# A change to a kernel

A Trainium2 kernel in raw Bass. Each change is traced through the code before it is run; then its result is given, and at the end why.

## The inputs

From the reference program:

~~~python
kernel_name = 'mk_recurrent_d2_jaxref_r8_859c8b'
~~~

The reference program's inputs, by name, type and shape:

~~~text
L0_attn_x: float32 [2, 1024, 256]
L0_attn_Wqk: float32 [256, 256]
L0_attn_bqk: float32 [256]
L0_attn_Wv: float32 [256, 256]
L0_attn_bv: float32 [256]
L0_attn_Wu: float32 [256, 256]
L0_attn_bu: float32 [256]
L0_attn_Wo: float32 [256, 256]
L0_attn_bo: float32 [256]
L0_attn_ln_g: float32 [256]
L0_attn_ln_b: float32 [256]
L0_ffn_norm_w: float32 [256]
L0_ffn_gate_w: float32 [32, 256]
L0_ffn_w13: float32 [32, 256, 256]
L0_ffn_w2: float32 [32, 128, 256]
L0_ffn_shared_gate_w: float32 [256, 128]
L0_ffn_shared_up_w: float32 [256, 128]
L0_ffn_shared_down_w: float32 [128, 256]
L1_attn_W_xproj: float32 [160, 256]
L1_attn_W_dt: float32 [256, 128]
L1_attn_b_dt: float32 [256]
L1_attn_A_log: float32 [256, 16]
L1_attn_D_param: float32 [256]
L1_ffn_sw1: float32 [341, 256]
L1_ffn_sw2: float32 [256, 341]
L1_ffn_sw3: float32 [341, 256]
L1_ffn_ew1: float32 [8, 341, 256]
L1_ffn_ew2: float32 [8, 256, 341]
L1_ffn_ew3: float32 [8, 341, 256]
L1_ffn_wr: float32 [8, 256]
~~~

## The kernel

This version passes the check below. Parts that the changes do not touch are left out, as marked.

~~~python
from contextlib import ExitStack
import concourse.bass as bass
from concourse import mybir
F32 = mybir.dt.float32
BF16 = mybir.dt.bfloat16
I32 = mybir.dt.int32
U32 = mybir.dt.uint32
ALU = mybir.AluOpType
ACT = mybir.ActivationFunctionType
AX_X = mybir.AxisListType.X
P = 128
D = 256
KD = D // P
BATCH, SEQ = 2, 1024
TOK = BATCH * SEQ
NT = TOK // P
HEAD = 16
E0, K0 = 32, 4
CAP0 = 2 * TOK * K0 // E0
I0 = 128
E1, K1 = 8, 2
H1 = D * 4 // 3
HB = -(-H1 // 3)
H1P = 3 * HB
N_STATE = 16
RANK = 128
EPS_LN = 1e-5
EPS_RMS = 1e-6
DROPPED = float(1 << 20)
def routed_tiles(experts, choices, multiple):
    n = (TOK * choices + experts * (P - 1)) // P
    return -(-n // multiple) * multiple
UNROLL = 4
# ... lines 34 to 36 left out
TILES1 = NT + R1
# ... lines 38 to 43 left out
BLOCKS_BK = [(b, k) for b in range(BATCH) for k in range(KD)]
UNITS = N_STATE * BATCH * KD
def later(t, k):
    assert isinstance(t, int) or t.min_val >= k, (t.min_val, k)
    return not isinstance(t, int) or t >= k
def pipeline(eng, n, unroll, *stages, pause=None):
    peel = 1 if min(lead for lead, _ in stages) >= 0 else 2
    def step(i, c):
        for lead, f in stages:
            if not isinstance(i, int) or 0 <= i + lead < n:
                f(i + lead, (c + lead) % unroll)
    for i in range(-max(lead for lead, _ in stages), peel * unroll):
        step(i, i)
    last = n - unroll
    cut = pause[0] // unroll if pause else peel
    for lo, hi in ((peel, cut), (cut, last // unroll)):
        if hi > lo:
            with eng.Fori(lo, hi, 1) as block:
                for c in range(unroll):
                    step(block * unroll + c, c)
        if pause and lo == peel:
            pause[1]()
    for i in range(last, n - min(lead for lead, _ in stages)):
        step(i, i)
def two_layers(nc, x, w_qvu, b_qvu, w_o, rows4, gate0, moe0, moe1, w_xproj, w_dt, per_channel, wr, out):
    rows0 = rows1 = nc.dram_tensor("rows", [TILES0 * P, D], F32, kind="Internal").ap()
    outs0 = nc.dram_tensor("outs0", [TILES0 * P, D], F32, kind="Internal").ap()
    outs1 = nc.dram_tensor("outs1", [TILES1 * P, D], F32, kind="Internal").ap()
    with ExitStack() as ctx:
        def sb(name, shape, dt=F32):
            return ctx.enter_context(nc.sbuf_tensor(name, shape, dt))
        def sem(name):
            return ctx.enter_context(nc.semaphore(name))
        class Area:
            def __init__(self, tensor, at=0):
                self.tensor, self.at = tensor, at
# ... lines 80 to 93 left out
        W = sb("W", [P, SLOTS0 * WIDTH0])
        X = sb("X", [P, NT, D])
        AR_H = sb("AR_H", [P, NT * D])
        AR_T = sb("AR_T", [P, NT * D])
        AR_U = sb("AR_U", [P, NT * D])
        R = sb("R", [P, 6144])
        H = AR_H[:, :].rearrange("p (t d) -> p t d", t=NT)
        U = AR_U[:, :].rearrange("p (t d) -> p t d", t=NT)
        XT = AR_T[:, :].rearrange("p (k n) -> p k n", k=KD)
        DELTA = AR_H[:, :].rearrange("p (k n) -> p k n", k=KD)
        DU = AR_U[:, :].rearrange("p (k n) -> p k n", k=KD)
        MB_SIZE = 1024 + 512 + 2 * H1P + 2 * 3 * P + 1024
        MB = Area(sb("MB", [P, MB_SIZE]))
        ROWS = MB.take(4, D)
        ROWS_T = MB.take(2, D)
        HID = MB.take(2, H1P)
        HID_T = MB.take(2, 3 * P)
        OUTS = MB.take(4, D)
        MC = Area(MB.tensor)
        DIAG = MC.take(2, K0 * P)
        BASE = MC.take(2, D)
# ... lines 115 to 121 left out
        CO_SIZE = 1266
        CO = Area(sb("CO", [P, CO_SIZE]))
        IDENT = CO.take(P)
        HALF = CO.take(P)
        BLOCKS = CO.take(P)
        BELOW = CO.take(P, dt=BF16)
        ONES = CO.take(P, dt=BF16)
        PICK = CO.take(2 * N_STATE, dt=BF16)
        IOTA_E = CO.take(E0)
        IOTA_P = CO.take(1)
        EXPERT = CO.take(1)
        STEPS = CO.take(NT)
        WEIGHT = CO.take(NT, K0)
        SLOT_IN = CO.take(K0, NT, dt=I32)
        SLOT_OUT = CO.take(K0, NT, dt=I32)
        W_AT = CO.take(TILES0 + 4, dt=I32)
        STAT = CO.take(4, 6)
        AGGR = CO.take(4, 2)
        MEAN_VAR = CO.take(NT, 2)
        RSTD = CO.take(NT)
        TOTAL = CO.take(NT)
        RRMS = CO.take(NT)
        A_NEG = CO.take(KD, N_STATE)
        B_DT = CO.take(KD)
        D_SKIP = CO.take(KD)
        VARS = CO.take(4)
        ROOTS = CO.take(4)
        PRODS = CO.take(4)
        EPS_COL = CO.take(1)
        assert CO.at <= CO_SIZE
        RA = Area(R)
        W_QVU = RA.take(KD, 3 * D)
        W_O = RA.take(KD, D)
        GATE0 = RA.take(KD, E0)
        B_QVU = RA.take(3 * D)
        ROW4 = RA.take(4, D)
        B_O, LN_G, LN_B, NORM_W = (ROW4[:, i, :] for i in range(4))
        TOP = RA.take(NT, 8)
        TOP_ID = RA.take(NT, 8, dt=U32)
        TOP_IDF = RA.take(NT, 8)
        SMALL = RA.take(5, E0)
        assert RA.at <= 6144
        RC = Area(R)
        GOT = RC.take(4, K0 + 1, D)
        TANH = RC.take(2, D)
        XT1_S = RC.take(2, D)
        assert RC.at <= 6144
        RS = Area(R)
        C_SB = RS.take(2, SEQ)
        DA = RS.take(2, SEQ)
        Z = RS.take(2, SEQ)
        RD = Area(R)
        DELTA_R = RD.take(TOK)
        BC = RD.take(TOK)
        assert RD.at <= 6144
        WA = Area(W, LATE0 * WIDTH0)
        Q_S = WA.take(2, D)
        V_S = WA.take(2, D)
        QT_S = WA.take(2, D)
        Z_S = WA.take(2, D)
        ZT_S = WA.take(2, D)
        KV = WA.take(BATCH * KD, P)
        assert WA.at <= SLOTS0 * WIDTH0
        MA = Area(MB.tensor)
        XT_S = MA.take(2, D)
        PRE = MA.take(2, 3 * D)
        ELU = MA.take(2, D)
        TH = MA.take(2, 2 * D)
# ... lines 190 to 192 left out
        WM = Area(W, RT0)
        STATS_X = WM.take(NT, 6)
        VARS_X = WM.take(2, NT)
        ROOTS_X = WM.take(2, NT)
        PRODS_X = WM.take(2, NT)
        WN = Area(W, LATE0 * WIDTH0)
        XN_S = WN.take(4, D)
        H_S = WN.take(4, D)
        HT_S = WN.take(4, D)
        assert WN.at <= SLOTS0 * WIDTH0
        WB = Area(W, SLOTS1 * WIDTH1)
        XN1 = WB.take(NT, D)
        W_DT = WB.take(D)
        W_XP = WB.take(KD, RANK + 96)
        WR = WB.take(KD, E1)
        BC3 = WB.take(TOK, dt=BF16)
        assert WB.at <= SLOTS0 * WIDTH0
        WC = Area(W)
        GOT1 = WC.take(NT, K1 + 1, D)
        GATED1 = WC.take(NT, D)
        TAIL = UNITS - TILES1
        SUM_LAG = 2
        PS = ctx.enter_context(nc.psum_tensor("PS", [P, 8, 512], F32))
        MIX_BANKS = ({"rows": (0, 5), "up": (1, 2), "hid": 3, "outs": (4, 6)},
                     {"rows": (0, 0), "up": (1, 1), "hid": 3, "outs": (4, 4)})
        TABLE_BANK = 7
        O_BANKS = (0, 1, 6, 7)
        SUM_BANK = 2
        Y_BANKS = (0, 5, 6, 7)
        SUM1_BANK = 1
        C_BANK, B_BANK = 5, 6
# ... lines 224 to 232 left out
            def __init__(self, n):
                self.diff, self.exps = sem(f"diff{n}"), sem(f"exps{n}")
                self.mask, self.ranks = sem(f"mask{n}"), sem(f"ranks{n}")
                self.slots, self.experts = sem(f"slots{n}"), sem(f"experts{n}")
                self.expert, self.row = sem(f"expert{n}"), sem(f"row{n}")
                self.scattered = sem(f"scattered{n}")
        r0, r1 = Routing(0), Routing(1)
# ... lines 240 to 259 left out
        m0, m1 = Mixture(0), Mixture(1)
# ... lines 261 to 279 left out
        xz_ready, dr_ready, bc3_ready = sem("xz_ready"), sem("dr_ready"), sem("bc3_ready")
        y_started = sem("y_started")
        dl_psum, dl_exp, dl_max, dl_ln, du_ready = sem("dl_psum"), sem("dl_exp"), sem("dl_max"), sem("dl_ln"), sem("du_ready")
        a_exp, a_ready, act_step = sem("a_exp"), sem("a_ready"), sem("act_step")
        c_spread, b_spread, c_copied, da_ready = sem("c_spread"), sem("b_spread"), sem("c_copied"), sem("da_ready")
# ... lines 285 to 287 left out
        def tiles_of(dram, t, n):
            return dram[bass.ds(t * P, n * P), :].rearrange("(j p) d -> p j d", p=P)
        def sums_and_y(first, on_sum, on_y):
            y = 0
            for t in range(first, NT):
                on_sum(t)
                while y <= t and y < 2 * (t - first) + 2:
                    on_y(y)
                    y += 1
            for t in range(y, NT):
                on_y(t)
        @block.sync
        def _(sp):
# ... lines 301 to 317 left out
                def load(t, c):
                    if later(t, 4):
                        sp.wait_ge(m.turned, t - 2)
                    sp.dma_start(ROWS[:, c:c + 2, :], tiles_of(rows, t, 2)).then_inc(m.loaded[c // 2], 16)
                def store(t, c):
                    sp.wait_ge(m.outs, t + 2)
                    sp.dma_start(tiles_of(outs, t, 2), OUTS[:, c:c + 2, :]).then_inc(m.stored[c // 2], 16)
# ... lines 325 to 330 left out
                def four_tiles(b):
                    store(4 * b - 4, 0)
                    load(4 * b + 4, 0)
                    store(4 * b - 2, 2)
                    load(4 * b + 6, 2)
# ... lines 336 to 342 left out
            def combine(c, outs, between):
                for i in range(4):
                    sp.dma_start(GOT[:, i, 0, :], outs[i * P:(i + 1) * P, :]).then_inc(c.shared[i], 16)
                with sp.Fori(1, NT // 4, 1) as b:
                    between(b)
                    for i in range(4):
                        sp.wait_ge(c.acc, 4 * b + (i - 3))
                        sp.dma_start(GOT[:, i, 0, :], outs[bass.ds((4 * b + i) * P, P), :]).then_inc(c.shared[i], 16)
            def load_w1(slot):
                at = bass.ds(slot * WIDTH1, WIDTH1)
                sp.dma_start(W[:, at], moe1[:, at]).then_inc(w1_loaded, 16)
            def first0():
                sp.wait_ge(h_stored, 16)
            def routed0():
                sp.wait_ge(zero_filled, 16 * R0 // 4)
                sp.wait_ge(r0.scattered, 16 * NT * K0)
                sp.wait_ge(h_stored, 16)
            def late_w0():
                sp.dma_start(W[:, LATE0 * WIDTH0:], moe0[:, LATE0 * WIDTH0:]).then_inc(w0_late, 16)
# ... lines 362 to 371 left out
            def two_w1(b):
                load_w1(2 * b - 2)
                load_w1(2 * b - 1)
# ... lines 375 to 379 left out
            def first1():
                sp.wait_ge(xn1_stored, 16)
            def routed1():
                sp.wait_ge(r1.scattered, 16 * NT * K1)
            run_mixture(m1, rows1, outs1, TILES1, first1, routed1, lambda: None)
            for i in range(2):
                sp.wait_ge(m1.stored[i], 4 * TILES1)
            sp.dma_start(GOT1[:, :, 0, :], tiles_of(outs1, 0, NT)).then_inc(c1.shared[0], 16)
            for g in range(4):
# ... lines 389 to 391 left out
        def pair(u, c):
            return (u - c) // 4 * 2 + c // 2
        def add_y(eng, half, u, c):
            if c % 2 != half:
                return
            eng.wait_ge(hc_ready, u + 1)
            if not later(u, 4):
                eng.wait_ge(y_started, c + 1)
            else:
                eng.wait_ge(y_added[half], pair(u, c))
            y = XT[:, half, (c // 2) * SEQ:(c // 2 + 1) * SEQ]
            eng.tensor_tensor(y, y, Z[:, half, :], ALU.add).then_inc(y_added[half], 1)
        @block.gpsimd
        def _(pool):
# ... lines 406 to 436 left out
            def keep_h(t, c):
                pool.wait_ge(h_ready, t + 1)
                pool.wait_ge(consts_ready, 1)
                pool.tensor_copy(H[:, bass.ds(t, 1), :], H_S[:, c:c + 1, :]).then_inc(rows_copied, 1)
            pipeline(pool, NT, 4, (0, keep_h))
            def scatter(src, rows, choices, tiles, done):
                for t in range(NT):
                    for k in range(choices):
                        pool.indirect_dma_start(
                            out=rows, out_offset=bass.IndirectOffsetOnAxis(ap=SLOT_IN[:, k, t:t + 1], axis=0),
                            in_=src[:, t, :], in_offset=None,
                            bounds_check=tiles * P - 1, oob_is_err=False).then_inc(done, 16)
# ... lines 449 to 452 left out
            def gather(c, outs, choices):
                for t in range(NT):
                    i = t % 4
                    if t >= 4:
                        pool.wait_ge(c.acc, t - 3)
                    for k in range(choices):
                        pool.indirect_dma_start(
                            out=GOT[:, i, 1 + k, :], out_offset=None, in_=outs,
                            in_offset=bass.IndirectOffsetOnAxis(ap=SLOT_OUT[:, k, t:t + 1], axis=0)).then_inc(c.got[i], 16)
            for i in range(2):
                pool.wait_ge(m0.stored[i], 4 * TILES0)
            gather(c0, outs0, K0)
            pool.wait_ge(r1.slots, 1)
            pool.wait_ge(c0.xn, NT)
            scatter(XN1, rows1, K1, TILES1, r1.scattered)
            def times_c(u, c):
                pool.wait_ge(scanned, u + 1)
                pool.wait_ge(c_copied, u + 2 - c % 2)
                pool.tensor_tensor(Z[:, c % 2, :], Z[:, c % 2, :], C_SB[:, c // 2, :], ALU.mult).then_inc(hc_ready, 1)
            pipeline(pool, TILES1, 4, (0, times_c), (0, lambda u, c: add_y(pool, 1, u, c)))
            def gather1(t):
                if t >= 4:
                    pool.wait_ge(c1.acc, t - 3)
                for k in range(K1):
                    pool.indirect_dma_start(
                        out=GOT1[:, t, 1 + k, :], out_offset=None, in_=outs1,
                        in_offset=bass.IndirectOffsetOnAxis(ap=SLOT_OUT[:, k, t:t + 1], axis=0)).then_inc(c1.got[t % 4], 16)
            for v in range(TAIL):
                times_c(TILES1 + v, (TILES1 + v) % 4)
                if v == 0:
                    for i in range(2):
                        pool.wait_ge(m1.stored[i], 4 * TILES1)
                gather1(v)
            for t in range(TAIL, NT):
                gather1(t)
        def mixture_outs(eng, m):
            bank = MIX_BANKS[m is m1]
            def copy_outs(t, c):
                eng.wait_ge(m.down, t + 1)
                if later(t, 4):
                    eng.wait_ge(m.stored[c // 2], 4 * t - 4 * c)
                src = PS[:, bank["outs"][c % 2], 0:D]
                copy = eng.tensor_copy(OUTS[:, c, :], src) if m is m0 else eng.copy(OUTS[:, c, :], src)
                copy.then_inc(m.outs, 1)
            return copy_outs
        def mixture_scalar(act, m, hidden, blocks, part):
            bank = MIX_BANKS[m is m1]
            def copy_rows_t(t, c):
                act.wait_ge(m.turned, t + 1)
                if later(t, 2):
                    act.wait_ge(m.hidden, t - 1)
                act.copy(ROWS_T[:, c % 2, :], PS[:, bank["rows"][c % 2], 0:D]).then_inc(m.rows_t, 1)
            def tanh(t, c):
                act.wait_ge(m.hidden, t + 1)
                if later(t, 2):
                    act.wait_ge(m.hid_turned, t - 1)
                act.activation(HID[:, c % 2, 0:hidden], PS[:, bank["up"][c % 2], 0:hidden], ACT.Tanh,
                               scale=0.5).then_inc(m.tanh, 1)
            def copy_hid_t(t, c):
                act.wait_ge(m.hid_turned, t + 1)
                if later(t, 2):
                    act.wait_ge(m.down, t - 1)
                act.copy(HID_T[0:part, c % 2, 0:blocks * P], PS[0:part, bank["hid"], 0:blocks * P]).then_inc(m.hid_t, 1)
            return copy_rows_t, tanh, copy_hid_t
        @block.scalar
        def _(act):
            def save_t(t, c):
                act.wait_ge(turned0, t + 1)
                if later(t, 4):
                    act.wait_ge(logits0, t - 3)
                act.copy(HT_S[:, c, :], PS[:, c, D:2 * D])
                act.copy(XT[:, :, bass.ds(t * P, P)],
                         PS[:, c, 0:D].rearrange("p (k n) -> p k n", k=KD)).then_inc(evac0, 1)
            pipeline(act, NT, 4, (0, save_t))
            def softmax(r, top, choices):
                act.wait_ge(r.diff, 1)
                act.activation(WEIGHT[:, :, 0:choices], WEIGHT[:, :, 0:choices], ACT.Exp).then_inc(r.exps, 1)
# ... lines 530 to 532 left out
            def stage_xt(t, c):
                c = c % 2
                act.wait_ge(evac0, NT)
                if later(t, 2):
                    act.wait_ge(qvu_ready, t - 1)
                act.copy(XT_S[:, c, :].rearrange("p (k n) -> p k n", k=KD),
                         XT[:, :, bass.ds(t * P, P)]).then_inc(xt_staged, 1)
            def tables(t, c):
                c = c % 2
                act.wait_ge(pre_ready, t + 1)
                if later(t, 2):
                    act.wait_ge(qv_ready, t - 1)
                act.activation(TH[:, c, :], PRE[:, c, D:3 * D], ACT.Tanh, scale=0.5)
                act.activation(ELU[:, c, :], ELU[:, c, :], ACT.Exp).then_inc(th_ready, 1)
            def save_qt(t, c):
                c = c % 2
                act.wait_ge(evac0, NT)
                act.wait_ge(q_turned, t + 1)
                act.wait_ge(xt_staged, t + 1)
                act.copy(XT[:, :, bass.ds(t * P, P)],
                         PS[:, 6 + c, 0:D].rearrange("p (k n) -> p k n", k=KD)).then_inc(qt_saved, 1)
            pipeline(act, NT, 4, (3, stage_xt), (0, save_qt), (2, tables))
            def stage_qt(t, c):
                if later(t, 2):
                    act.wait_ge(o_ready, t - 1)
                act.wait_ge(qt_saved, NT)
                act.copy(QT_S[:, c % 2, :].rearrange("p (k n) -> p k n", k=KD),
                         XT[:, :, bass.ds(t * P, P)]).then_inc(qt_staged, 1)
            def copy_zt(t, c):
                act.wait_ge(z_turned, t + 1)
                if later(t, 2):
                    act.wait_ge(wo_done, t - 1)
                act.copy(ZT_S[:, c % 2, :], PS[:, 2 + c % 2, 0:D]).then_inc(zt_ready, 1)
            def deviation(t, c):
                act.wait_ge(o_stats, t + 1)
                act.activation(STAT[:, 2 + c % 2, 2:3], STAT[:, 2 + c % 2, 1:2], ACT.Sqrt, bias=EPS_COL).then_inc(o_dev, 1)
            pipeline(act, NT, 4, (3, stage_qt), (1, deviation), (0, copy_zt))
            rows_t, tanh, hid_t = mixture_scalar(act, m0, I0, 1, P)
            pipeline(act, TILES0, UNROLL, (2, rows_t), (1, tanh), (0, hid_t))
            def tanh_acc(cm, t, c):
                act.wait_ge(cm.acc, t + 1)
                if later(t, 2):
                    act.wait_ge(cm.x, t - 1)
                act.activation(TANH[:, c % 2, :], PS[:, SUM_BANK + c, 0:D], ACT.Tanh, scale=0.5).then_inc(cm.tanh, 1)
            def diagonals(cm, m, t, i, choices, tiles):
                act.wait_ge(consts_ready, 1)
                if later(t, 2):
                    act.wait_ge(cm.acc, t - 1)
                else:
                    act.wait_ge(m.turned, tiles)
                for k in range(choices):
                    last = act.activation(DIAG[:, i, k * P:(k + 1) * P], IDENT, ACT.Copy, scale=WEIGHT[:, t, k:k + 1])
                last.then_inc(cm.diag, 1)
            def save_xt1(t, i):
                act.wait_ge(c0.turned, t + 1)
                if later(t, 2):
                    act.wait_ge(c0.logits, t - 1)
                act.copy(XT1_S[:, i, :], PS[:, i, 0:D])
                act.copy(XT[:, :, bass.ds(t * P, P)],
                         PS[:, i, 0:D].rearrange("p (k n) -> p k n", k=KD)).then_inc(c0.xt, 1)
            pipeline(act, NT, 4, (2, lambda t, c: diagonals(c0, m0, t, c % 2, K0, TILES0)),
                     (0, lambda t, c: tanh_acc(c0, t, c)), (-4, lambda t, c: save_xt1(t, c % 2)))
            act.wait_ge(small1_loaded, 96)
            act.activation(A_NEG, A_NEG, ACT.Exp).then_inc(a_exp, 1)
            for j in range(4):
                if j == 2:
                    softmax(r1, TOP1, K1)
                act.wait_ge(xz_ready, j + 1)
                act.copy(DELTA_R[:, 512 * j:512 * j + 512], PS[:, j % 2, :])
                act.copy(BC[0:96, 512 * j:512 * j + 512], PS[0:96, 2 + j % 2, :]).then_inc(dr_ready, 1)
            for n in range(8):
                k, j = n // 4, n % 4
                act.wait_ge(dl_max, n + 1)
                part = DU[:, k, 512 * j:512 * j + 512]
                act.activation(part, PS[:, j, :], ACT.Abs, bias=B_DT[:, k:k + 1]).then_inc(act_step, 1)
                act.wait_ge(act_step, n + 1)
                act.activation(part, part, ACT.Exp, scale=-1.0).then_inc(dl_exp, 1)
            act.wait_ge(dl_exp, 8)
            for b, k in BLOCKS_BK:
                part = DU[:, k, b * SEQ:(b + 1) * SEQ]
                act.activation(part, part, ACT.Ln, bias=1.0).then_inc(dl_ln, 1)
            def copy_c(u, c):
                act.wait_ge(c_spread, u + 1)
                if later(u, 4):
                    act.wait_ge(hc_ready, u - c % 2 - 2)
                h = 512 * (c % 2)
                act.copy(C_SB[:, c // 2, h:h + 512], PS[:, C_BANK, :]).then_inc(c_copied, 1)
            def decay(u, c):
                act.wait_ge(a_ready, 1)
                act.wait_ge(du_ready, c + 1)
                if later(u, 2):
                    act.wait_ge(scanned, u - 1)
                n = (u - c) // 4
                act.activation(DA[:, c % 2, :], DELTA[:, c % 2, (c // 2) * SEQ:(c // 2 + 1) * SEQ], ACT.Exp,
                               scale=A_NEG[:, c % 2, bass.ds(n, 1)]).then_inc(da_ready, 1)
                if not later(u, 4):
                    y = XT[:, c % 2, (c // 2) * SEQ:(c // 2 + 1) * SEQ]
                    act.activation(y, y, ACT.Copy, scale=D_SKIP[:, c % 2:c % 2 + 1]).then_inc(y_started, 1)
            rows_t, tanh, hid_t = mixture_scalar(act, m1, H1P, 3, HB)
            copy_outs = mixture_outs(act, m1)
            pipeline(act, TILES1, UNROLL, (2, rows_t), (1, decay), (1, tanh), (0, hid_t), (2, copy_c), (-1, copy_outs))
            def tanh1(t):
                act.wait_ge(c1.acc, t + 1)
                act.activation(GATED1[:, t, :], PS[:, SUM1_BANK + t % 4, 0:D], ACT.Tanh, scale=0.5).then_inc(c1.tanh, 1)
            diagonals(c1, m1, 0, 0, K1, TILES1)
            for v in range(NT + SUM_LAG):
                if v < TAIL:
                    copy_c(TILES1 + v, (TILES1 + v) % 4)
                    decay(TILES1 + v, (TILES1 + v) % 4)
                t = v - SUM_LAG
                if t >= 0:
                    if t + 1 < NT:
                        diagonals(c1, m1, t + 1, (t + 1) % 2, K1, TILES1)
                    tanh1(t)
        def mixture_vector(dve, m, up, scale_cols):
            bank = MIX_BANKS[m is m1]
            def gate(t, c):
                dve.wait_ge(m.tanh, t + 1)
                hid = HID[:, c % 2, 0:scale_cols]
                dve.scalar_tensor_tensor(out=hid, in0=hid, scalar=1.0, in1=PS[:, bank["up"][c % 2], 0:scale_cols],
                                         op0=ALU.add, op1=ALU.mult).then_inc(m.half, 1)
                dve.wait_ge(m.half, t + 1)
                dve.tensor_tensor(hid, hid, up(c), ALU.mult).then_inc(m.gated, 1)
            return gate
        @block.vector
        def _(dve):
            steps = [0]
            def link(ins):
                steps[0] += 1
                ins.then_inc(v_step, 1)
                dve.wait_ge(v_step, steps[0])
            def chain(sem, start):
                n = [0]
                def then(ins):
                    n[0] += 1
                    ins.then_inc(sem, 1)
                    dve.wait_ge(consts_ready, 1)
                    dve.wait_ge(sem, start + n[0])
                return then, n
            def rsqrt(then, y, v, tmp):
                then(dve.tensor_scalar(y.bitcast(I32), v.bitcast(I32), 1, None, ALU.logical_shift_right))
                then(dve.tensor_scalar(y.bitcast(I32), y.bitcast(I32), -1.0, float(0x5f3759df), ALU.mult, ALU.add))
                for _ in range(3):
                    then(dve.tensor_tensor(tmp, y, y, ALU.mult))
                    then(dve.tensor_tensor(tmp, tmp, v, ALU.mult))
                    then(dve.tensor_scalar(tmp, tmp, -0.5, 1.5, ALU.mult, ALU.add))
                    then(dve.tensor_tensor(y, y, tmp, ALU.mult))
            def move(out, src):
                return dve.tensor_scalar(out, src, 1.0, None, ALU.mult)
            for t in range(NT):
                if t % 4 == 0:
# ... lines 684 to 698 left out
            def rows_xn(t, c):
                if later(t, 4):
                    dve.wait_ge(turned0, t - 3)
                dve.tensor_scalar(XN_S[:, c, :], X[:, t, :], MEAN_VAR[:, t, 0:1], RSTD[:, bass.ds(t, 1)],
                                  ALU.subtract, ALU.mult).then_inc(xn_s_done, 1)
            def rows_h(t, c):
                if later(t, 4):
                    dve.wait_ge(rows_copied, t - 3)
                dve.wait_ge(xn_s_done, t + 1)
                dve.scalar_tensor_tensor(out=H_S[:, c, :], in0=XN_S[:, c, :], scalar=RRMS[:, bass.ds(t, 1)],
                                         in1=NORM_W, op0=ALU.mult, op1=ALU.mult).then_inc(h_ready, 1)
            pipeline(dve, NT, 4, (1, rows_xn), (0, rows_h))
            def maps(area, experts, choices):
                a = Area(*area)
                chosen = a.take(choices, NT, experts)
                slot = a.take(NT, experts)
                cut = a.take(NT, experts)
                mask = cut.rearrange("p t e -> p (t e)")[:, 0:NT * experts // 2].bitcast(BF16)
                return chosen, slot, cut, mask
# ... lines 718 to 741 left out
            def place(r, experts, choices, cap, small, area, rank, count, width):
# ... lines 743 to 791 left out
                dve.tensor_scalar(EXPERT, at, float(width), None, ALU.mult).then_inc(r.expert, 1)
            def table(r, routed):
                dve.wait_ge(r.row, 1)
                dve.tensor_copy(W_AT[0:1, 1 + NT:1 + NT + routed], PS[0:1, TABLE_BANK, 0:routed]).then_inc(r.experts, 1)
# ... lines 796 to 801 left out
            def bias_qvu(t, c):
                dve.wait_ge(qvu_ready, t + 1)
                if later(t, 2):
                    dve.wait_ge(qv_ready, t - 1)
                for lo, hi, bank in ((0, 2 * D, 0), (2 * D, 3 * D, 1)):
                    last = dve.tensor_tensor(PRE[:, c, lo:hi], PS[:, 2 * c + bank, 0:hi - lo], B_QVU[:, lo:hi], ALU.add)
                last.then_inc(pre_done, 1)
                dve.wait_ge(pre_done, t + 1)
                dve.tensor_scalar(ELU[:, c, :], PRE[:, c, 0:D], 0.0, None, ALU.min).then_inc(pre_ready, 1)
# ... lines 811 to 824 left out
            def keep_heads(b):
                dve.wait_ge(kv_added, (b + 1) * NT // BATCH)
                for k in range(KD):
                    last = dve.tensor_tensor(KV[:, b * KD + k, :], PS[:, 4 + k, 0:P], BLOCKS, ALU.mult)
                last.then_inc(kv_ready, 1)
# ... lines 830 to 833 left out
            def centre(t, c):
                dve.wait_ge(o_dev, t + 1)
                dve.reciprocal(STAT[:, 2 + c % 2, 2:3], STAT[:, 2 + c % 2, 2:3]).then_inc(z_step, 1)
                if later(t, 2):
                    dve.wait_ge(z_turned, t - 1)
                dve.scalar_tensor_tensor(out=Z_S[:, c % 2, :], in0=PS[:, O_BANKS[c], 0:D], scalar=STAT[:, 2 + c % 2, 0:1],
                                         in1=LN_G, op0=ALU.subtract, op1=ALU.mult).then_inc(z_step, 1)
            def sums_o(t, c):
                dve.wait_ge(o_ready, t + 1)
                dve.bn_stats(STAT[:, c % 2, :], PS[:, O_BANKS[c], 0:D]).then_inc(o_sums, 1)
            def scale(t, c):
                dve.wait_ge(z_step, 3 * t + 2)
                dve.scalar_tensor_tensor(out=Z_S[:, c % 2, :], in0=Z_S[:, c % 2, :], scalar=STAT[:, 2 + c % 2, 2:3],
                                         in1=LN_B, op0=ALU.mult, op1=ALU.add).then_inc(z_step, 1)
            def stats_o(t, c):
                dve.wait_ge(consts_ready, 1)
                dve.wait_ge(o_sums, t + 1)
                dve.bn_aggr(STAT[:, 2 + c % 2, 0:2], STAT[:, c % 2, :]).then_inc(o_stats, 1)
            def times_u(t, c):
                dve.wait_ge(z_step, 3 * t + 3)
                dve.scalar_tensor_tensor(out=Z_S[:, c % 2, :], in0=Z_S[:, c % 2, :], scalar=0.5, in1=U[:, t, :],
                                         op0=ALU.mult, op1=ALU.mult).then_inc(z_ready, 1)
            def make_s(t, c):
                dve.wait_ge(wo_done, t + 1)
                dve.wait_ge(z_ready, t + 1)
                dve.tensor_tensor(U[:, t, :], PS[:, 4 + c % 2, 0:D], B_O, ALU.add).then_inc(s_ready, 1)
# ... lines 860 to 866 left out
            def base0(t, c):
                if later(t, 2):
                    dve.wait_ge(c0.acc, t - 1)
                else:
                    dve.wait_ge(m0.turned, TILES0)
                    dve.wait_ge(m0.hidden, TILES0)
                dve.tensor_scalar(BASE[:, c % 2, :], X[:, t, :], MEAN_VAR[:, t, 0:1], RSTD[:, bass.ds(t, 1)],
                                  ALU.subtract, ALU.mult).then_inc(xn_again, 1)
                dve.wait_ge(c0.shared[c], 4 * t - 4 * c + 16)
                dve.wait_ge(xn_again, t + 1)
                dve.scalar_tensor_tensor(out=BASE[:, c % 2, :], in0=GOT[:, c, 0, :], scalar=0.5, in1=BASE[:, c % 2, :],
                                         op0=ALU.mult, op1=ALU.add).then_inc(c0.base, 1)
            def new_x(cm, t, c, s):
                i = c % 2
                dve.wait_ge(cm.tanh, t + 1)
                dve.scalar_tensor_tensor(out=TANH[:, i, :], in0=TANH[:, i, :], scalar=1.0, in1=PS[:, SUM_BANK + c, 0:D],
                                         op0=ALU.add, op1=ALU.mult).then_inc(gated, 1)
                dve.wait_ge(gated, t + 1)
                s(t, c).then_inc(sg_done, 1)
                dve.wait_ge(sg_done, t + 1)
                dve.scalar_tensor_tensor(out=X[:, t, :], in0=TANH[:, i, :], scalar=0.5, in1=X[:, t, :],
                                         op0=ALU.mult, op1=ALU.add).then_inc(cm.x, 1)
            xn1_made, n1, n1_sums = sem("xn1_made"), sem("n1"), sem("n1_sums")
            GROUP_STEPS = 1 + 1 + 14 + 1
            def norm1(t, i):
# ... lines 892 to 910 left out
                for j in range(4):
                    u = first + j
                    if later(u, 4):
                        dve.wait_ge(c0.turned, u - 3)
                    else:
                        dve.wait_ge(m0.down, TILES0)
                        dve.wait_ge(m0.stored[0], 4 * TILES0)
# ... lines 918 to 920 left out
                    move(XN1[:, u, :], XN1_S[:, j, :]).then_inc(c0.xn, 1)
            pipeline(dve, NT, 4, (2, base0),
                     (0, lambda t, c: new_x(c0, t, c, lambda t, c: dve.tensor_tensor(
                         TANH[:, c % 2, :], TANH[:, c % 2, :], U[:, t, :], ALU.mult))),
                     (0, norm1))
            dve.wait_ge(a_exp, 1)
            dve.tensor_scalar(A_NEG, A_NEG, -1.0, None, ALU.mult).then_inc(a_ready, 1)
            choose(r1, PS[:, 7, :], c0.logits, E1, K1, TOP1, TOP1_ID, TOP1_IDF, (MB.tensor, RT1))
            place(r1, E1, K1, TOK, SMALL1, (MB.tensor, RT1), PS[:, 6, 0:NT * E1], PS[:, 5, 0:E1], WIDTH1)
            def positive_part(n):
                k, j = n // 4, n % 4
                dve.wait_ge(dl_psum, n + 1)
                dve.tensor_scalar(DELTA[:, k, 512 * j:512 * j + 512], PS[:, j, :], B_DT[:, k:k + 1], 0.0,
                                  ALU.add, ALU.max).then_inc(dl_max, 1)
            def bc_part(q):
                parts = slice(0, 96 - 32 * q)
                if q == 0:
                    dve.wait_ge(dr_ready, 4)
                else:
                    link(dve.tensor_tensor(BC[parts, :], BC[parts, :], BC3[parts, :], ALU.subtract))
                rounded = dve.tensor_copy(BC3[parts, :], BC[parts, :])
                if q < 2:
                    link(rounded)
                else:
                    rounded.then_inc(bc3_ready, 1)
            for n in range(4):
                positive_part(n)
            bc_part(0)
            positive_part(4)
            positive_part(5)
            bc_part(1)
            positive_part(6)
            positive_part(7)
            bc_part(2)
            table(r1, R1)
            for n, (b, k) in enumerate(BLOCKS_BK):
                dve.wait_ge(dl_ln, n + 1)
                part = slice(b * SEQ, (b + 1) * SEQ)
                link(dve.tensor_tensor(DELTA[:, k, part], DELTA[:, k, part], DU[:, k, part], ALU.add))
                dve.tensor_tensor(DU[:, k, part], DELTA[:, k, part], XT[:, k, part], ALU.mult).then_inc(du_ready, 1)
            def input_b(u, c):
                dve.wait_ge(du_ready, c + 1)
                dve.wait_ge(b_spread, u + 2 - c % 2)
                if later(u, 2):
                    dve.wait_ge(y_added[c % 2], pair(u, c))
                lo = (c // 2) * SEQ
                dve.tensor_tensor(Z[:, c % 2, :].rearrange("p (a b) -> p a b", a=2),
                                  DU[:, c % 2, lo:lo + SEQ].rearrange("p (a b) -> p a b", a=2),
                                  PS[:, B_BANK:B_BANK + 2, :], ALU.mult).then_inc(bu_ready, 1)
            def scan(u, c):
                dve.wait_ge(da_ready, u + 1)
                dve.wait_ge(bu_ready, u + 1)
                dve.tensor_tensor_scan(Z[:, c % 2, :], DA[:, c % 2, :], Z[:, c % 2, :], 0.0,
                                       ALU.mult, ALU.add).then_inc(scanned, 1)
            gate = mixture_vector(dve, m1, lambda c: PS[:, 2, 0:H1P], H1P)
            pipeline(dve, TILES1, UNROLL, (-2, lambda u, c: add_y(dve, 0, u, c)), (0, input_b), (0, scan), (1, gate))
            def gate1(t):
                dve.wait_ge(c1.tanh, t + 1)
                dve.scalar_tensor_tensor(out=GATED1[:, t, :], in0=GATED1[:, t, :], scalar=1.0,
                                         in1=PS[:, SUM1_BANK + t % 4, 0:D], op0=ALU.add, op1=ALU.mult).then_inc(gated, 1)
            def x_out(t):
                dve.wait_ge(c1.y_rows, t + 1)
                dve.wait_ge(gated, NT + t + 1)
                dve.tensor_tensor(GATED1[:, t, :], GATED1[:, t, :], PS[:, Y_BANKS[t % 4], 0:D], ALU.mult).then_inc(sg_done, 1)
                dve.wait_ge(sg_done, NT + t + 1)
                dve.scalar_tensor_tensor(out=X[:, t, :], in0=GATED1[:, t, :], scalar=0.5, in1=X[:, t, :],
                                         op0=ALU.mult, op1=ALU.add).then_inc(c1.x, 1)
            for v in range(TAIL + 2):
                u = TILES1 + v
                if v >= 2:
                    add_y(dve, u % 2, u - 2, (u - 2) % 4)
                if v < TAIL:
                    input_b(u, u % 4)
                    scan(u, u % 4)
                if v > SUM_LAG:
                    gate1(v - SUM_LAG - 1)
            sums_and_y(TAIL + 2 - SUM_LAG - 1, gate1, x_out)
        def mixture_tensor(pe, m, hidden, blocks, part, width, banks):
            bank = MIX_BANKS[m is m1]
            two = 2 if m is m0 else 1
            def turn(t, c):
                pe.wait_ge(m.loaded[c // 2], 4 * t - 4 * c + 16)
                if later(t, two):
                    pe.wait_ge(m.rows_t, t + 1 - two)
                for k in range(KD):
                    last = pe.transpose(PS[:, bank["rows"][c % 2], k * P:(k + 1) * P], ROWS[:, c, k * P:(k + 1) * P], IDENT)
                last.then_inc(m.turned, 1)
            slots = SLOTS0 if m is m0 else SLOTS1
            at = {}
            def load(first, n):
                return nc.values_load_multi_w_load_instructions(
                    W_AT[0:1, bass.ds(first + 1, n)], engines=[mybir.EngineType.PE], min_val=0,
                    max_val=(slots - 1) * width, skip_runtime_bounds_check_because="VectorE keeps the table in range")[1]
            def table(t, c):
                if not isinstance(t, int) and c == 0:
                    at.clear()
                    for j, value in enumerate(load(t - 1, UNROLL + 2)):
                        at[j - 1] = value
            def offset(t, step):
                if not isinstance(t, int):
                    return at[step]
                if t not in at:
                    n = min(UNROLL, (TILES0 if m is m0 else TILES1) - t)
                    for j, value in enumerate(load(t, n)):
                        at[t + j] = value
                return at[t]
            def up(t, c):
                e = offset(t, c or UNROLL)
                pe.wait_ge(m.rows_t, t + 1)
                if m is m0:
                    if later(t, 2):
                        pe.wait_ge(m.gated, t - 1)
                    for k in range(KD):
                        last = pe.matmul(PS[:, 1 + c % 2, 0:2 * hidden], ROWS_T[:, c % 2, k * P:(k + 1) * P],
                                         W[:, bass.ds(e + 2 * k * hidden, 2 * hidden)], start=(k == 0), stop=(k == KD - 1))
                else:
                    if later(t, 1):
                        pe.wait_ge(m.gated, t)
# ... lines 1039 to 1043 left out
                last.then_inc(m.hidden, 1)
            def turn_hidden(t, c):
                pe.wait_ge(m.gated, t + 1)
                if later(t, 1):
                    pe.wait_ge(m.hid_t, t)
                for k in range(blocks):
                    last = pe.transpose(PS[0:part, bank["hid"], k * P:(k + 1) * P], HID[:, c % 2, k * part:(k + 1) * part], IDENT)
                last.then_inc(m.hid_turned, 1)
            def down(t, c):
                e = offset(t, -1 if c == UNROLL - 1 else c)
                pe.wait_ge(m.hid_t, t + 1)
                if later(t, two):
                    pe.wait_ge(m.outs, t + 1 - two)
                for k in range(blocks):
                    last = pe.matmul(PS[:, bank["outs"][c % 2], 0:D], HID_T[0:part, c % 2, k * P:(k + 1) * P],
                                     W[0:part, bass.ds(e + KD * 2 * hidden + k * D, D)],
                                     start=(k == 0), stop=(k == blocks - 1))
                last.then_inc(m.down, 1)
            return table, turn, up, turn_hidden, down
        @block.tensor
        def _(pe):
            pe.wait_ge(consts_ready, 1)
            def turn0(t, c):
                pe.wait_ge(h_ready, t + 1)
                if later(t, 4):
                    pe.wait_ge(evac0, t - 3)
                for i, rows in enumerate((XN_S, H_S)):
                    for k in range(KD):
                        last = pe.transpose(PS[:, c, i * D + k * P:i * D + (k + 1) * P],
                                            rows[:, c, k * P:(k + 1) * P], IDENT)
                last.then_inc(turned0, 1)
            def logits(t, c):
                pe.wait_ge(evac0, t + 1)
                for k in range(KD):
                    last = pe.matmul(PS[:, 7, bass.ds(t * E0, E0)], HT_S[:, c, k * P:(k + 1) * P], GATE0[:, k, :],
                                     start=(k == 0), stop=(k == KD - 1))
                last.then_inc(logits0, 1)
# ... lines 1081 to 1100 left out
            def qvu(t, c):
                pe.wait_ge(xt_staged, t + 1)
                if later(t, 2):
                    pe.wait_ge(pre_ready, t - 1)
                for lo, hi, bank in ((0, 2 * D, 0), (2 * D, 3 * D, 1)):
                    for k in range(KD):
                        last = pe.matmul(PS[:, 2 * c + bank, 0:hi - lo], XT_S[:, c, k * P:(k + 1) * P],
                                         W_QVU[:, k, lo:hi], start=(k == 0), stop=(k == KD - 1))
                last.then_inc(qvu_ready, 1)
# ... lines 1110 to 1129 left out
            def out_heads(t, c):
                pe.wait_ge(qt_staged, t + 1)
                if later(t, 4):
                    pe.wait_ge(z_ready, t - 3)
                for k in range(KD):
                    last = pe.matmul(PS[:, O_BANKS[c], k * P:(k + 1) * P], QT_S[:, c % 2, k * P:(k + 1) * P],
                                     KV[:, t // half * KD + k, :], start=True, stop=True)
                last.then_inc(o_ready, 1)
            def turn_z(t, c):
                pe.wait_ge(z_ready, t + 1)
                if later(t, 2):
                    pe.wait_ge(zt_ready, t - 1)
                for k in range(KD):
                    last = pe.transpose(PS[:, 2 + c % 2, k * P:(k + 1) * P], Z_S[:, c % 2, k * P:(k + 1) * P], IDENT)
                last.then_inc(z_turned, 1)
            def out_proj(t, c):
                pe.wait_ge(zt_ready, t + 1)
                if later(t, 2):
                    pe.wait_ge(s_ready, t - 1)
                for k in range(KD):
                    last = pe.matmul(PS[:, 4 + c % 2, 0:D], ZT_S[:, c % 2, k * P:(k + 1) * P], W_O[:, k, :],
                                     start=(k == 0), stop=(k == KD - 1))
                last.then_inc(wo_done, 1)
            pipeline(pe, NT, 4, (2, out_heads), (0, turn_z), (-1, out_proj))
            def table_row(r, routed):
                pe.wait_ge(r.expert, 1)
                pe.matmul(PS[0:1, TABLE_BANK, 0:routed], EXPERT, IDENT[:, 0:routed], start=True, stop=True).then_inc(r.row, 1)
            pe.wait_ge(w0_loaded, 16)
            pe.wait_ge(s_ready, NT)
            table_row(r0, R0)
            table, turn, up, turn_hidden, down = mixture_tensor(pe, m0, I0, 1, P, WIDTH0, 2)
            def all_experts():
                pe.wait_ge(w0_late, 32)
                pe.wait_ge(r0.experts, 1)
            pipeline(pe, TILES0, UNROLL, (0, table), (2, turn), (1, up), (0, turn_hidden), (-1, down),
                     pause=(NT - UNROLL, all_experts))
            pe.wait_ge(small1_loaded, 96)
            pe.wait_ge(m0.outs, TILES0)
            def sum_rows(cm, t, c, choices):
# ... lines 1169 to 1175 left out
                for k in range(choices):
                    terms.append((DIAG[:, i, k * P:(k + 1) * P], GOT[:, c, 1 + k, :]))
                for n, (weights, rows) in enumerate(terms):
                    last = pe.matmul(PS[:, SUM_BANK + c, 0:D], weights, rows, start=(n == 0), stop=(n == len(terms) - 1))
                last.then_inc(cm.acc, 1)
            def turn1(t, c):
                pe.wait_ge(c0.xn, t + 1)
                if later(t, 2):
                    pe.wait_ge(c0.xt, t - 1)
                for k in range(KD):
                    last = pe.transpose(PS[:, c % 2, k * P:(k + 1) * P], XN1_S[:, c, k * P:(k + 1) * P], IDENT)
                last.then_inc(c0.turned, 1)
            def logits1(t, c):
                pe.wait_ge(c0.xt, t + 1)
                for k in range(KD):
                    last = pe.matmul(PS[:, 7, bass.ds(t * E1, E1)], XT1_S[:, c % 2, k * P:(k + 1) * P], WR[:, k, :],
                                     start=(k == 0), stop=(k == KD - 1))
                last.then_inc(c0.logits, 1)
            pipeline(pe, NT, 4, (0, lambda t, c: sum_rows(c0, t, c, K0)), (-4, turn1), (-5, logits1))
            for j in range(4):
                if j == 2:
                    ranks(r1, (MB.tensor, RT1), E1, K1, PS[:, 6, 0:NT * E1], PS[:, 5, 0:E1])
                if j >= 2:
                    pe.wait_ge(dr_ready, j - 1)
                for lo, hi, bank in ((0, RANK, j % 2), (RANK, RANK + 96, 2 + j % 2)):
                    for k in range(KD):
                        last = pe.matmul(PS[0:hi - lo, bank, :], W_XP[:, k, lo:hi], XT[:, k, 512 * j:512 * j + 512],
                                         start=(k == 0), stop=(k == KD - 1))
                last.then_inc(xz_ready, 1)
            def low_rank(n):
                k, j = n // 4, n % 4
                if n >= 4:
                    pe.wait_ge(act_step, n - 3)
                pe.matmul(PS[:, j, :], W_DT[:, k * P:(k + 1) * P], DELTA_R[:, 512 * j:512 * j + 512],
                          start=True, stop=True).then_inc(dl_psum, 1)
            pe.wait_ge(dr_ready, 4)
            for n in range(8):
                low_rank(n)
            table_row(r1, R1)
            pe.wait_ge(bc3_ready, 1)
            pe.wait_ge(dl_exp, 8)
            pe.wait_ge(dl_max, 8)
            pe.wait_ge(w1_loaded, 16 * SLOTS1)
            def spread(row, part, bank):
                return pe.matmul(PS[:, bank, :], PICK[0:96, bass.ds(row, 1)].broadcast_to([96, P]),
                                 BC3[0:96, part:part + 512], start=True, stop=True)
            def spread_b(u, c):
                if c % 2:
                    return
                if later(u, 2):
                    pe.wait_ge(bu_ready, u)
                for h in range(2):
                    last = spread((u - c) // 4, (c // 2) * SEQ + 512 * h, B_BANK + h)
                last.then_inc(b_spread, 2)
            def spread_c(u, c):
                if later(u, 1):
                    pe.wait_ge(c_copied, u)
                spread((u - c) // 4 + N_STATE, c * 512, C_BANK).then_inc(c_spread, 1)
            table, turn, up, turn_hidden, down = mixture_tensor(pe, m1, H1P, 3, HB, WIDTH1, 1)
            pe.wait_ge(r1.experts, 1)
            pipeline(pe, TILES1, UNROLL, (0, table), (2, turn), (1, up), (1, spread_b), (0, turn_hidden), (2, spread_c),
                     (-1, down))
            def sum1(t):
                if t == 0:
                    pe.wait_ge(c1.shared[0], 16)
                    pe.wait_ge(m1.outs, TILES1)
                pe.wait_ge(c1.diag, t + 1)
                pe.wait_ge(c1.got[t % 4], 16 * K1 * (t // 4 + 1))
                if t >= 4:
                    pe.wait_ge(gated, NT + t - 3)
                bank = PS[:, SUM1_BANK + t % 4, 0:D]
                pe.matmul(bank, HALF, GOT1[:, t, 0, :], start=True, stop=False)
                for k in range(K1):
                    last = pe.matmul(bank, DIAG[:, t % 2, k * P:(k + 1) * P], GOT1[:, t, 1 + k, :], start=False,
                                     stop=(k == K1 - 1))
                last.then_inc(c1.acc, 1)
            def turn_y(t):
                if t == 0:
                    for half in range(KD):
                        pe.wait_ge(y_added[half], UNITS // KD)
                if t >= 4:
                    pe.wait_ge(c1.x, t - 3)
                for k in range(KD):
                    last = pe.transpose(PS[:, Y_BANKS[t % 4], k * P:(k + 1) * P], XT[:, k, t * P:(t + 1) * P], IDENT)
                last.then_inc(c1.y_rows, 1)
            for v in range(TAIL):
                spread_b(TILES1 + v, (TILES1 + v) % 4)
                spread_c(TILES1 + v, (TILES1 + v) % 4)
                if v >= SUM_LAG:
                    sum1(v - SUM_LAG)
            sums_and_y(TAIL - SUM_LAG, sum1, turn_y)
def kernel(**inputs):
# ... lines 1268 to 1271 left out
    def blocks(w):
        return w.reshape(-1, P, w.shape[1]).transpose(1, 0, 2)
    def expert0(w13, w2):
        return np.concatenate([blocks(w13).reshape(P, -1), blocks(w2).reshape(P, -1)], axis=1)
    def expert1(w1, w3, w2):
        z = np.zeros((P, KD, 2, H1P), np.float32)
        z[:, :, 0, :H1] = blocks(w1.T)
        z[:, :, 1, :H1] = blocks(w3.T)
        d = np.zeros((H1P, D), np.float32)
        d[:H1] = w2.T
        e = np.zeros((P, 3, D), np.float32)
        e[:HB] = d.reshape(3, HB, D).transpose(1, 0, 2)
        return np.concatenate([z.reshape(P, -1), e.reshape(P, -1)], axis=1)
    shared0 = expert0(np.concatenate([g["L0_ffn_shared_gate_w"], g["L0_ffn_shared_up_w"]], axis=1),
                      g["L0_ffn_shared_down_w"])
# ... lines 1287 to 1292 left out
    def halves(v):
        return v.reshape(KD, P, -1).transpose(1, 0, 2).reshape(P, -1)
# ... lines 1295 to 1311 left out
    args = [nc.dram_tensor(k, a.shape, mybir.dt.from_np(a.dtype), kind="ExternalInput").ap() for k, a in arrays.items()]
    out = nc.dram_tensor("out_dram", (P, NT, D), F32, kind="ExternalOutput").ap()
# ... lines 1314 to 1317 left out
~~~

## The check

Each version is built for the chip and then run in the instruction-level simulator with its race detector on. The run must end, and the outputs must be finite and agree with the reference within bounds. A version can fail by a data race, a semaphore race, a deadlock, NaN or inf, wrong values, a read of memory that it has not written, or a refusal by the build. The simulator fills memory that was never written with NaN and refuses most reads of bytes that still belong to an earlier tile.

## Change 1, to the kernel above

~~~diff
--- before.py
+++ after.py
@@ -607,6 +607,9 @@
                 act.activation(part, PS[:, j, :], ACT.Abs, bias=B_DT[:, k:k + 1]).then_inc(act_step, 1)
                 act.wait_ge(act_step, n + 1)
                 act.activation(part, part, ACT.Exp, scale=-1.0).then_inc(dl_exp, 1)
+            rows_t, tanh, hid_t = mixture_scalar(act, m1, H1P, 3, HB)
+            for t in range(2):
+                rows_t(t, t)
             act.wait_ge(dl_exp, 8)
             for b, k in BLOCKS_BK:
                 part = DU[:, k, b * SEQ:(b + 1) * SEQ]
@@ -628,9 +631,12 @@
                 if not later(u, 4):
                     y = XT[:, c % 2, (c // 2) * SEQ:(c // 2 + 1) * SEQ]
                     act.activation(y, y, ACT.Copy, scale=D_SKIP[:, c % 2:c % 2 + 1]).then_inc(y_started, 1)
-            rows_t, tanh, hid_t = mixture_scalar(act, m1, H1P, 3, HB)
+            def more_rows_t(t, c):
+                if later(t, 2):
+                    rows_t(t, c)
             copy_outs = mixture_outs(act, m1)
-            pipeline(act, TILES1, UNROLL, (2, rows_t), (1, decay), (1, tanh), (0, hid_t), (2, copy_c), (-1, copy_outs))
+            pipeline(act, TILES1, UNROLL, (2, more_rows_t), (1, decay), (1, tanh), (0, hid_t), (1, copy_c),
+                     (-1, copy_outs))
             def tanh1(t):
                 act.wait_ge(c1.acc, t + 1)
                 act.activation(GATED1[:, t, :], PS[:, SUM1_BANK + t % 4, 0:D], ACT.Tanh, scale=0.5).then_inc(c1.tanh, 1)
@@ -953,9 +959,11 @@
             positive_part(7)
             bc_part(2)
             table(r1, R1)
-            for n, (b, k) in enumerate(BLOCKS_BK):
-                dve.wait_ge(dl_ln, n + 1)
-                part = slice(b * SEQ, (b + 1) * SEQ)
+            def delta_u(u, c):
+                if later(u, 4):
+                    return
+                dve.wait_ge(dl_ln, c + 1)
+                k, part = c % 2, slice(c // 2 * SEQ, (c // 2 + 1) * SEQ)
                 link(dve.tensor_tensor(DELTA[:, k, part], DELTA[:, k, part], DU[:, k, part], ALU.add))
                 dve.tensor_tensor(DU[:, k, part], DELTA[:, k, part], XT[:, k, part], ALU.mult).then_inc(du_ready, 1)
             def input_b(u, c):
@@ -973,7 +981,8 @@
                 dve.tensor_tensor_scan(Z[:, c % 2, :], DA[:, c % 2, :], Z[:, c % 2, :], 0.0,
                                        ALU.mult, ALU.add).then_inc(scanned, 1)
             gate = mixture_vector(dve, m1, lambda c: PS[:, 2, 0:H1P], H1P)
-            pipeline(dve, TILES1, UNROLL, (-2, lambda u, c: add_y(dve, 0, u, c)), (0, input_b), (0, scan), (1, gate))
+            pipeline(dve, TILES1, UNROLL, (1, delta_u), (-2, lambda u, c: add_y(dve, 0, u, c)), (0, input_b), (0, scan),
+                     (1, gate))
             def gate1(t):
                 dve.wait_ge(c1.tanh, t + 1)
                 dve.scalar_tensor_tensor(out=GATED1[:, t, :], in0=GATED1[:, t, :], scalar=1.0,
@@ -1212,7 +1221,6 @@
             for n in range(8):
                 low_rank(n)
             table_row(r1, R1)
-            pe.wait_ge(bc3_ready, 1)
             pe.wait_ge(dl_exp, 8)
             pe.wait_ge(dl_max, 8)
             pe.wait_ge(w1_loaded, 16 * SLOTS1)
@@ -1224,6 +1232,9 @@
                     return
                 if later(u, 2):
                     pe.wait_ge(bu_ready, u)
+                else:
+                    pe.wait_ge(bc3_ready, 1)
+                    pe.wait_ge(r1.experts, 1)
                 for h in range(2):
                     last = spread((u - c) // 4, (c // 2) * SEQ + 512 * h, B_BANK + h)
                 last.then_inc(b_spread, 2)
@@ -1232,8 +1243,7 @@
                     pe.wait_ge(c_copied, u)
                 spread((u - c) // 4 + N_STATE, c * 512, C_BANK).then_inc(c_spread, 1)
             table, turn, up, turn_hidden, down = mixture_tensor(pe, m1, H1P, 3, HB, WIDTH1, 1)
-            pe.wait_ge(r1.experts, 1)
-            pipeline(pe, TILES1, UNROLL, (0, table), (2, turn), (1, up), (1, spread_b), (0, turn_hidden), (2, spread_c),
+            pipeline(pe, TILES1, UNROLL, (0, table), (2, turn), (1, up), (1, spread_b), (0, turn_hidden), (1, spread_c),
                      (-1, down))
             def sum1(t):
                 if t == 0:
~~~

### Trace

1. The diff, in order.
- Scalar, after the Abs/Exp loop: `rows_t(0,0)` and `rows_t(1,1)` are issued before the `Ln` loop. They touch PSUM bank 0, `ROWS_T`, `m1.turned` and `m1.rows_t`.
- Scalar pipeline: `more_rows_t` skips t<2, and `copy_c` goes from lead 2 to lead 1 (bank 5, `C_SB`, `c_spread`, `c_copied`, `hc_ready`).
- Vector: the loop over `BLOCKS_BK` becomes the stage `delta_u` at lead 1 (`DELTA`, `DU`, `XT`, `dl_ln`, `du_ready`, `v_step`).
- Tensor: `bc3_ready` leaves the preamble, and both it and `r1.experts` are waited in `spread_b` for u<2. `spread_c` goes to lead 1 (bank 5).

2. Trips. The Scalar and Tensor pipelines still have a maximum lead of 2 and a minimum of -1, so they start at i=-2 with peel 2. The Vector pipeline has leads 1 to -2, so it starts at i=-1 with peel 2. In a Fori, `delta_u` gets `block*4+c+1` with minimum 9, and `later(u, 4)` is true, so it returns and no `link` lands in a loop. `more_rows_t` has minimum 10 and always calls `rows_t`. Each stage still covers 0..TILES1-1, and the tails start at TILES1.

3. Does `up(0)` now read an unwritten table? Step i=-1 on Tensor is `turn(1)`, `up(0)`, `spread_b(0)`, `turn_hidden(-1)` skipped, `spread_c(0)`. So `up(0)` loads before the `r1.experts` wait. It calls `load(0, 4)`, which reads `W_AT[0:1, 1:5]`. The moved wait guards `W_AT[0:1, 1 + NT:1 + NT + routed]`, columns from 17 on. These bytes are disjoint. Mixture 0 likewise reads the low columns before `all_experts` at i=12, so they are filled without the table; their writer is in a left-out part. The next load is in `up(4)`, after `spread_b(0)`. The first routed tile is t=16, far behind it. Closed.

4. Banks freed early. `turn(0)` writes bank 0 and `up(0)` writes the up banks (partly left out; `gate` reads banks 1 and 2). The last users of banks 0 to 3 are `low_rank`, the Abs reads and `positive_part`. Tensor still does `pe.wait_ge(dl_exp, 8)` and `pe.wait_ge(dl_max, 8)` first, and each `dl_exp` follows its Abs through `act_step`. `table(r1, R1)` may still be reading bank 7. Which new write touches bank 7? `spread_b` writes banks 6 and 7, with `pe.wait_ge(r1.experts, 1)` in front for u=0. `spread_c(0)` writes bank 5 behind that wait in the same queue. Banks 5 and 6 were read by `place`, whose closing `r.expert` is awaited in `table_row`. No collision: the Trainium skill's PSUM page counts collisions by bank and quadrant, and every pair sharing a bank here has a wait.

5. `BC3` is read by both `spread_b` and `spread_c`, and only `spread_b(0)` waits on it. `spread_c(0)` is at lead 1 in the same step and later in the list, so it comes behind the wait. Had it stayed at lead 2, it would have been issued at i=-2, ahead of the wait; the diff moves it. u=1 has odd c and returns from `spread_b`, but it follows u=0. This closes.

6. Scratch under `ROWS_T`. `MB` holds `ROWS` 0..1024 and `ROWS_T` 1024..1536 words, and routing 1 uses `(MB.tensor, RT1)` at an offset not printed. Could the early `rows_t(0)` overwrite live maps? It waits for `m1.turned` 1, set by `turn(0)`, which follows `table_row(r1, R1)` with `pe.wait_ge(r.expert, 1)`. That increment is on the last printed line of `place`. Tensor's own `ranks` is earlier in its queue. `dl_max` 8 further puts Vector beyond `place` altogether. The maps are dead whatever RT1 is.

7. Start-up cycles. Scalar `rows_t(0)` needs `turn(0)`, which needs `dl_exp` 8 (already issued by Scalar), `dl_max` 8, `w1_loaded` and the shared row load. `rows_t(1)` needs `turn(1)`, which waits `m.rows_t` 1. `turn(1)` precedes `up(0)` and `spread_b(0)`, so the wait on `r1.experts` cannot hold it. Vector reaches `table(r1, R1)` without needing `dl_ln`. Then Scalar does the four `Ln` blocks.

8. First trips with `delta_u`.
- Vector i=-1: `delta_u(0)` (`dl_ln` 1) gives `du_ready` 1; `gate(0)` waits `m.tanh` 1.
- Scalar i=-1: `decay(0)` needs `du_ready` 1, `tanh(0)` needs `hidden` 1 from `up(0)`, and `copy_c(0)` needs `c_spread` 1.
- Vector i=0: `delta_u(1)`, `input_b(0)` (`b_spread` 2), `scan(0)`, `gate(1)`.
- Scalar i=0: `rows_t(2)` needs `turned` 3 and `hidden` 1; `decay(1)` needs `du_ready` 2, available after `gate(0)`; `tanh(1)` needs `up(1)`, which needs `gated` 1.
- Tensor i=0: `turn(2)` needs `rows_t` 2, already given; `spread_c(1)` needs `c_copied` 1 from Scalar i=-1.
- Tensor i=1: `up(2)` precedes `spread_b(2)`, which needs `bu_ready` 2 from `input_b(1)` at Vector i=1; that needs `du_ready` 2, raised by `delta_u(1)` at Vector i=0, and `b_spread` 2.
- Vector i=2: `delta_u(3)` precedes `gate(3)`, so `decay(3)` gets `du_ready` 4. `add_y(0)` needs `hc_ready` 1, thus `c_copied` 2, given by `copy_c(1)` at Scalar i=0.
No cycle here.

9. Does the smaller lead of `copy_c` stall a middle trip? At Vector step i (even), `add_y(i-2)` needs `times_c(i-2)`, hence `c_copied` ≥ i, that is `copy_c(i-1)` in Scalar step i-2. Its prerequisites are `hid_t(i-2)` (through `gate(i-2)`, Vector step i-3) and `spread_c(i-1)`, Tensor step i-2. All lie behind Vector step i. For overwrite, `copy_c(6)` waits `hc_ready` 4, needing `times_c(3)`, `scanned` 4 and `c_copied` 4, all earlier. At the end, `times_c(TILES1-2)` needs `c_copied` TILES1, given by the pipeline's last `copy_c`. The tail continues with the same counts.

10. Blocks and data of `delta_u`. For c=0..3, k=c%2 and batch=c//2 give (0,0),(0,1),(1,0),(1,1), equal to `BLOCKS_BK` and to the `Ln` order. Scalar's in-place `D_SKIP` scaling of `XT` now runs while later blocks are unmultiplied. Is original `XT` lost? `decay(c)` scales only block c, after `act.wait_ge(du_ready, c + 1)`, and `add_y` follows `y_started`. Each block's product is finished first. `DELTA` is ordered before the product by `link`, a real semaphore wait, as the Trainium skill's VectorE page demands for a same-engine read after write.

11. Overlays in `R`. `DA` (2048..4096) covers `BC`. `decay(0)` waits `du_ready` 1, and `delta_u(0)` follows `bc_part(2)` on Vector. Is the last `BC` read done? `delta_u` starts with a linked add behind it in a strict FIFO, and its completed product raises `du_ready`. `C_SB` covers `DELTA_R`; `copy_c(0)` waits `c_spread` 1, beyond all `low_rank` matmuls, as matmuls complete in program order.

12. Operands are unchanged in kind: no new dtype, engine or allocation. Left-out parts (`run_mixture`, part of `mixture_tensor`, `ranks`, `place`, `norm1`) are not altered.

13. Weighing: nothing found fails. The riskiest new access is the table load in `up(0)` ahead of `r1.experts`, closed by the write range `1 + NT:1 + NT + routed` lying above the columns it reads. Second is the early `ROWS_T` write, closed by `pe.wait_ge(r.expert, 1)`. The forecast is that the version should pass, with the unseen fill of the low table columns as the remaining doubt.

Verdict before the run: it passes the check (chance of passing: 90 in 100).

### Result

The version passed the check.

## Why change 1 passed

A near version failed with a data race:

~~~text
PsumBankConflict: PSUM bank conflict (core 0): PE WRITE(PS) and the earlier DVE READ(PS) both use PSUM bank 7, partitions 0-31, and nothing orders them: the earlier instruction is DVE instruction #1003 and engine PE is only synchronized with DVE instructions through #1002.
Prior Instruction I-4337 : DVE TensorCopy wait:S[row1]>=1 out=[dt.int32@CO_set+787:[[1266, 1], [1, 40]]] in=[dt.float32@PS_set+3584:[[4096, 1], [1, 40]]]  update:S[experts1]++1
[cut]
~~~

From that version to this one:

~~~diff
--- before.py
+++ after.py
@@ -1023,6 +1023,4 @@
             def table(t, c):
                 if not isinstance(t, int) and c == 0:
-                    if m is m1:
-                        pe.wait_ge(r1.experts, 1)
                     at.clear()
                     for j, value in enumerate(load(t - 1, UNROLL + 2)):
@@ -1237,4 +1235,5 @@
                 else:
                     pe.wait_ge(bc3_ready, 1)
+                    pe.wait_ge(r1.experts, 1)
                 for h in range(2):
                     last = spread((u - c) // 4, (c // 2) * SEQ + 512 * h, B_BANK + h)
~~~

The riskiest point is PSUM bank 7. Vector's `table(r1, R1)` reads `PS[0:1, TABLE_BANK, 0:routed]` with `TABLE_BANK = 7`. `spread_b(0)` writes `B_BANK + h`, banks 6 and 7. The change removes the `r1.experts` wait in front of the pipeline, and `spread_b(0)` is issued at i=-1.

`bc3_ready` cannot order the pair, because `bc_part(2)` raises it just before the table copy in Vector's queue. The line that keeps it right is `pe.wait_ge(r1.experts, 1)` in the `else` branch of `spread_b`. The table copy itself raises that semaphore.

In the near version that branch waits only for `bc3_ready`. The `r1.experts` wait sits in the Tensor `table` stage, under `not isinstance(t, int) and c == 0`, so it first runs at the Fori block that starts at t=8. The message fits: the DVE TensorCopy #1003 updates `experts1`, and PE is synchronized only through #1002. The PE instruction's name is cut; it is likely the first `spread_b` write to bank 7.

The deciding rule is the message's, one PSUM bank and overlapping partitions with no order. The Trainium skill's PSUM page agrees, by bank and quadrant. The wait still precedes every read of the routed columns, which start at 17: `up(0)` loads only columns 1 to 4.

On a chip. No chip run of this version is shown, and a pass in the simulator leaves that open.

The trace in hindsight. The forecast was right. Step 4 decided it: it named banks 6 and 7 as the targets of `spread_b`, the possible late reader `table(r1, R1)`, and the moved wait in front of u=0. That is the pair that the near version loses. Step 13 nevertheless ranked the `up(0)` table load as the riskiest access, while the near run broke at bank 7. Step 3 rested on a left-out writer for the low `W_AT` columns, and step 6 relied on the partly left out `place`. The pass settles in the simulator that the low columns are filled in time and that the early `ROWS_T` write meets no live data.

To carry over. When a wait is moved from in front of a pipeline into one of its stages, check every PSUM bank it guarded as well as the data it announced, and find the first peeled step that writes such a bank. A semaphore raised by the instruction just before the reader does not cover the reader.
